# A change to a kernel

A Trainium2 kernel in raw Bass. Each change is traced through the code before it is run; then its result is given, and at the end why.

## The inputs

From the reference program:

~~~python
kernel_name = 'mk_cond_resid_d1_seqx_r4_2e2794'
_drawn_inputs = setup_inputs
def setup_inputs(seed: int=0):
    np.random.seed(seed)
    _w = jnp.asarray
    def _rec_inputs():
        import jax
        import jax.numpy as jnp
        _rk = jax.random.key(seed)
        x = 8.748e-05 + 1 * jax.random.normal(jax.random.fold_in(_rk, 1), (16, 256, 512), jnp.float32)
        _lenS = 256 - jax.random.randint(jax.random.fold_in(_rk, 7), (16,), 0, max(1, 256 // 4) + 1, jnp.int32)
        _lenS2 = 256 - jax.random.randint(jax.random.fold_in(_rk, 8), (16,), 0, max(1, 256 // 4) + 1, jnp.int32)
        cond_2048 = -9.80646e-05 + 1.00041 * jax.random.normal(jax.random.fold_in(_rk, 11), (16, 512), jnp.float32)
        return (x, cond_2048)
    x, cond_2048 = _rec_inputs()
    def _L0_cond_setup():
        import jax, jax.numpy as jnp
        import numpy as np
        DT = 0.01
        EPSILON = 0.08
        ALPHA = 0.7
        BETA = 0.8
        CLAMP = 20.0
        B, T, N = (64, 128, 512)
        def _derivative(q, p, drive, coupling, bias):
            i_couple = jnp.tanh(q) @ coupling.T
            dq = q - q ** 3 / 3.0 - p + drive + i_couple + bias
            dp = EPSILON * (q + ALPHA - BETA * p)
            return (dq, dp)
        def _rk4_step(q, p, drive, coupling, bias):
            dq1, dp1 = _derivative(q, p, drive, coupling, bias)
            dq2, dp2 = _derivative(q + 0.5 * DT * dq1, p + 0.5 * DT * dp1, drive, coupling, bias)
            dq3, dp3 = _derivative(q + 0.5 * DT * dq2, p + 0.5 * DT * dp2, drive, coupling, bias)
            dq4, dp4 = _derivative(q + DT * dq3, p + DT * dp3, drive, coupling, bias)
            q_next = q + DT / 6.0 * (dq1 + 2 * dq2 + 2 * dq3 + dq4)
            p_next = p + DT / 6.0 * (dp1 + 2 * dp2 + 2 * dp3 + dp4)
            q_next = jnp.clip(q_next, -CLAMP, CLAMP)
            p_next = jnp.clip(p_next, -CLAMP, CLAMP)
            return (q_next, p_next)
        key = jax.random.key(seed)
        k1, k2, k3, k4 = jax.random.split(key, 4)
        return {'q0': jax.random.normal(k1, (B, N), dtype=jnp.float32), 'p0': jax.random.normal(k2, (B, N), dtype=jnp.float32), 'input_drive_seq': jax.random.normal(k3, (B, T, N), dtype=jnp.float32), 'coupling': jax.random.normal(k4, (N, N), dtype=jnp.float32) * 0.01, 'bias': jnp.zeros((N,), dtype=jnp.float32)}
    _L0_cond_all = _L0_cond_setup()
    _L0_cond_in = {k: v for k, v in _L0_cond_all.items() if k in ('coupling', 'bias')}
    del _L0_cond_all
    return {'x': x, 'cond_2048': cond_2048, 'L0_cond_coupling': _L0_cond_in['coupling'], 'L0_cond_bias': _L0_cond_in['bias']}
def setup_inputs(seed=0):
    import zlib
    import numpy as np
    out = dict(_drawn_inputs(seed))
    spreads = {'L0_cond_bias': (0.0, 0.1)}
    factors = {}
    for name, (base, spread) in spreads.items():
        noise = np.random.default_rng([zlib.crc32(name.encode()), seed]).standard_normal(out[name].shape)
        drawn = base * np.exp(spread * noise) if base else spread * noise
        out[name] = jnp.asarray(drawn.astype(out[name].dtype))
    for name, factor in factors.items():
        out[name] = (out[name] * factor).astype(out[name].dtype)
    return out
~~~

## The kernel

This version passes the check below. Lines that stand in the diff are not repeated here, as marked.

~~~python
import concourse.bass as bass
from concourse import mybir
from contextlib import ExitStack
fp32 = mybir.dt.float32
fp16 = mybir.dt.float16
u32 = mybir.dt.uint32
ALU = mybir.AluOpType
ACT = mybir.ActivationFunctionType
# ... lines 9 to 17 stand in the diff
    J = N // P
    F = J * B
    K = 4
    CH = 4
    NCH = T // CH
    ROWS = B * CH
    SG = K * CH
    x_chunks = x.rearrange("b (c t) n -> c b t n", t=CH)
    out_chunks = out.rearrange("b (c t) (h jj n) -> c jj b t h n", t=CH, jj=2, n=P)
    ctx = ExitStack()
    with ctx:
        def sb(name, shape, dt=fp32):
            return ctx.enter_context(nc.sbuf_tensor(name, shape, dt))
        def pb(name, shape):
            return ctx.enter_context(nc.psum_tensor(name, shape, fp32))
        def sem(name):
            return ctx.enter_context(nc.semaphore(name))
        ident = sb("ident", [P, P])
        c_nat = sb("c_nat", [P, J, N])
        w_scaled = sb("w_scaled", [P, N])
        w_rest = sb("w_rest", [P, N])
        w_hi = sb("w_hi", [P, J, N], fp16)
        w_lo = sb("w_lo", [P, J, N], fp16)
# ... lines 41 to 48 stand in the diff
        x_nat = sb("x_nat", [ROWS, N])
        x_t = sb("x_t", [P, CH, F])
        x3 = sb("x3", [P, 3, F])
        drive3 = sb("drive3", [P, 3, F])
        y_t = sb("y_t", [P, F * CH])
        y_nat = sb("y_nat", [P, J // 2, P])
        q_in = sb("q_in", [P, K, F])
        q0 = sb("q0", [P, F])
        p_in = sb("p_in", [P, K, F])
# ... lines 58 to 64 stand in the diff
        base = sb("base", [P, K, F])
# ... lines 66 to 72 stand in the diff
        dq_twice = sb("dq_twice", [P, F])
# ... lines 74 to 80 stand in the diff
        y_ps = pb("y_ps", [P, J // 2, P])
        setup_ps = pb("setup_ps", [P, F + J])
        ident_zeroed, ident_ready = sem("ident_zeroed"), sem("ident_ready")
# ... lines 84 to 99 stand in the diff
                body(i, False, False)
            body(NCH - 1, False, True)
        block = ctx.enter_context(nc.Block())
        @block.sync
        def _(sp):
            sp.dma_start(c_nat[:, :, :], coupling.rearrange("(j p) m -> p j m", p=P)).then_inc(coupling_in, 16)
            sp.dma_start(cond_nat[:, :], cond).then_inc(cond_in, 16)
            sp.dma_start(bias_nat[:, :], bias.rearrange("(j p) -> j p", p=P)).then_inc(bias_in, 16)
            sp.dma_start(x_nat[:, :], x_chunks[0]).then_inc(x_in, 16)
            def chunk(i, first, last):
                if not last:
                    sp.wait_ge(x_turned, i + 1)
                if not first:
                    store(i - 1)
                    sp.wait_ge(y_stored, 32 * i)
                if not last:
                    sp.dma_start(x_nat[:, :], x_chunks[i + 1]).then_inc(x_in, 16)
            def store(c):
                sp.wait_ge(y_out_ready, c + 1)
                for jj in range(2):
                    sp.dma_start(out_chunks[c, jj], y_nat[jj * ROWS:(jj + 1) * ROWS, :, :]).then_inc(y_stored, 16)
            over_chunks(sp, chunk)
            store(NCH - 1)
            sp.wait_ge(y_stored, 32 * NCH)
        @block.tensor
        def _(pe):
            pe.wait_ge(ident_ready, 1)
            pe.wait_ge(cond_in, 16)
            for j in range(J):
                pe.transpose(setup_ps[:, j * B:(j + 1) * B], cond_nat[:, j * P:(j + 1) * P], ident[0:B, 0:B])
            pe.wait_ge(bias_in, 16)
            pe.transpose(setup_ps[:, F:F + J], bias_nat[:, :], ident[0:J, 0:J]).then_inc(setup_turned, 1)
            pe.wait_ge(coupling_in, 16)
            for k in range(J):
                if k >= 2:
                    pe.wait_ge(weights_taken, k - 1)
                for j in range(J):
                    last = pe.transpose(wt_ps[k % 2][:, j * P:(j + 1) * P], c_nat[:, j, k * P:(k + 1) * P], ident[:, :])
                last.then_inc(weights_turned, 1)
            def turn_x(c):
                for j in range(J):
                    last = pe.transpose(x_ps[:, j * ROWS:(j + 1) * ROWS], x_nat[:, j * P:(j + 1) * P],
                                        ident[0:ROWS, 0:ROWS])
                last.then_inc(x_turned, 1)
            def turn_y(c):
                pe.wait_ge(y_done, CH * (c + 1))
                for h in range(J // 2):
                    last = pe.transpose(y_ps[:, h, :], y_t[:, h * P:(h + 1) * P], ident[:, :])
                last.then_inc(y_turned, 1)
# ... lines 149 to 197 stand in the diff
                        step = CH * i + s
                        tanh_parts(SG * i + K * s + k, k, step)
                        if k == 2 and not (last and s == CH - 1):
                            act.wait_ge(drive_ready, step + 1)
                            if s == CH - 1:
                                act.wait_ge(x_turned, i + 2)
                            take_x(step + 1, (s + 1) % CH)
                        if s == 0 and k == 3 and not first:
                            take_y(i - 1)
            def take_y(c):
                act.wait_ge(y_turned, c + 1)
# ... lines 209 to 215 stand in the diff
            pool.wait_ge(ident_zeroed, 1)
            nc.gpsimd.affine_select(out=ident[:, :], in_=ident[:, :], compare_op=ALU.not_equal, fill=1.0, base=0,
                                    pattern=[[-1, P]], channel_multiplier=1).then_inc(ident_ready, 1)
            pool.wait_ge(top_of_rows, 1)
            nc.gpsimd.partition_all_reduce(c_top[:, 3:4], c_top[:, 2:3], P, bass.bass_isa.ReduceOp.max).then_inc(top_of_all, 1)
            pool.wait_ge(bias_ready, 1)
            def add_bias(step):
                pool.wait_ge(x_next, step + 1)
# ... lines 224 to 256 stand in the diff
        def _(dve):
            links = [0]
            def link(ins):
                links[0] += 1
                ins.then_inc(setup_chain, 1)
                dve.wait_ge(setup_chain, links[0])
            dve.wait_ge(coupling_in, 16)
            link(dve.tensor_reduce(c_top[:, 0:1], c_nat[:, :, :], AX.XY, ALU.max))
            link(dve.tensor_reduce(c_top[:, 1:2], c_nat[:, :, :], AX.XY, ALU.min))
# ... lines 266 to 371 stand in the diff
                    for k in range(K):
                        n = SG * i + K * s + k
                        step = CH * i + s
                        close(n, k)
                        if k < K - 1:
                            ahead(n + 1, k + 1, step)
                        elif not (last and s == CH - 1):
                            ahead(n + 1, 0, step + 1)
            over_chunks(dve, chunk)
            clip_q(K * T)
_INS = ["x", "cond_2048", "L0_cond_coupling", "L0_cond_bias"]
def kernel(**inputs):
    import numpy as _np
    import concourse.bacc as _bacc
    from concourse import mybir as _mybir
    from concourse.bass_utils import run_bass_kernel_spmd as _run
    nc = _bacc.Bacc("TRN2", target_bir_lowering=False, num_devices=1)
    arrays, args = {}, []
    for name in _INS:
        a = _np.ascontiguousarray(inputs[name])
        arrays[f"in_{name}"] = a
        args.append(nc.dram_tensor(f"in_{name}", a.shape, _mybir.dt.from_np(a.dtype), kind="ExternalInput").ap())
    shape = tuple(inputs["x"].shape)
    args.append(nc.dram_tensor("out_0", shape, _mybir.dt.float32, kind="ExternalOutput").ap())
    build(nc, *args)
    r = _run(nc, [arrays], core_ids=[0])
    return r.results[0]["out_0"]
~~~

## The check

Each version is built for the chip and then run in the instruction-level simulator with its race detector on. The run must end, and the outputs must be finite and agree with the reference within bounds. A version can fail by a data race, a semaphore race, a deadlock, NaN or inf, wrong values, a read of memory that it has not written, or a refusal by the build. The simulator fills memory that was never written with NaN and refuses most reads of bytes that still belong to an earlier tile.

## Change 1, to the kernel above

~~~diff
--- before.py
+++ after.py
@@ -9,9 +9,9 @@
 AX = mybir.AxisListType
 DT, EPSILON, ALPHA, BETA, CLAMP = 0.01, 0.08, 0.7, 0.8, 20.0
 LO = 2048.0
-STEP_H = [0.5 * DT, 0.5 * DT, DT, DT / 6]
-SCALE_OF = [0, 0, 1, 2]
 H3 = [0.5 * DT, DT, DT / 6]
+H_OF = [0, 0, 1, 2]
+G_TIMES = [H3[m] / H3[0] for m in H_OF]
 def build(nc, x, cond, coupling, bias, out):
     B, T, N = x.shape
     P = 128
@@ -41,8 +41,8 @@
         c_top = sb("c_top", [P, 4])
         inv_s = sb("inv_s", [P, 1])
         s_up = sb("s_up", [P, 1])
-        g_hi_scale = sb("g_hi_scale", [P, 3])
-        g_lo_scale = sb("g_lo_scale", [P, 3])
+        scales = sb("scales", [P, 4])
+        bounds = sb("bounds", [P, 2])
         cond_nat = sb("cond_nat", [B, N])
         bias_nat = sb("bias_nat", [J, P])
         bias3 = sb("bias3", [P, 3, F])
@@ -58,7 +58,7 @@
         p_new = sb("p_new", [P, F])
         t_hilo = sb("t_hilo", [P, J, 2, B], fp16)
         t_full = sb("t_full", [P, F])
-        t_hi_up = sb("t_hi_up", [P, F], fp16)
+        t_lo_top = sb("t_lo_top", [P, 2])
         q_sq = sb("q_sq", [P, F])
         cubic = sb("cubic", [P, F])
         q_drive3 = sb("q_drive3", [P, 3, F])
@@ -66,7 +66,7 @@
         pre = sb("pre", [P, K, F])
         part = sb("part", [P, F])
         leak = sb("leak", [P, K, F])
-        alpha2 = sb("alpha2", [P, 2, F])
+        alpha3 = sb("alpha3", [P, 3, F])
         p_off = sb("p_off", [P, 2, F])
         base_last = sb("base_last", [P, F])
         dq = sb("dq", [P, 3, F])
@@ -74,7 +74,8 @@
         dq_sum2 = sb("dq_sum2", [P, F])
         dq_sum = sb("dq_sum", [P, F])
         leak_twice = sb("leak_twice", [P, 2, F])
-        leak_sum = sb("leak_sum", [P, 3, F])
+        leak_sum = sb("leak_sum", [P, 4, F])
+        q_true = sb("q_true", [P, F])
         wt_ps = [pb("wt_ps0", [P, N]), pb("wt_ps1", [P, N])]
         g_ps = pb("g_ps", [P, J, 2, B])
         x_ps = pb("x_ps", [P, F * CH])
@@ -84,16 +85,21 @@
         coupling_in, cond_in, bias_in = sem("coupling_in"), sem("cond_in"), sem("bias_in")
         top_of_rows, top_of_all, setup_chain = sem("top_of_rows"), sem("top_of_all"), sem("setup_chain")
         weights_turned, weights_taken = sem("weights_turned"), sem("weights_taken")
-        setup_turned, bias_ready, p_start = sem("setup_turned"), sem("bias_ready"), sem("p_start")
+        setup_turned, bias_ready, scales_ready = sem("setup_turned"), sem("bias_ready"), sem("scales_ready")
         x_in, x_turned = sem("x_in"), sem("x_turned")
         y_turned, y_out_ready, y_stored = sem("y_turned"), sem("y_out_ready"), sem("y_stored")
         x_next, drive_ready, q_clipped, p_clipped = sem("x_next"), sem("drive_ready"), sem("q_clipped"), sem("p_clipped")
-        p_off_ready, y_done, pool_prev = sem("p_off_ready"), sem("y_done"), sem("pool_prev")
-        sums_ready, dq_doubled, leak_doubled, leak_sum_a = (sem("sums_ready"), sem("dq_doubled"), sem("leak_doubled"), sem("leak_sum_a"))
-        drives_added, step_sum, p_summed = sem("drives_added"), sem("step_sum"), sem("p_summed")
-        q_ready, leak_ready, th_hi, th_full = sem("q_ready"), sem("leak_ready"), sem("th_hi"), sem("th_full")
-        th_hi_up, th_lo, sq_ready, cubic_ready = sem("th_hi_up"), sem("th_lo"), sem("sq_ready"), sem("cubic_ready")
-        pre_ready, coupled, part_ready = sem("pre_ready"), sem("coupled"), sem("part_ready")
+        p_off_ready, q_drive_ready, q_unscaled = sem("p_off_ready"), sem("q_drive_ready"), sem("q_unscaled")
+        y_done, sum_chain, sums_ready = sem("y_done"), sem("sum_chain"), sem("sums_ready")
+        step_sum, p_summed = sem("step_sum"), sem("p_summed")
+        leak_ready, sq_ready, cubic_ready, pre_ready = (sem("leak_ready"), sem("sq_ready"), sem("cubic_ready"),
+                                                        sem("pre_ready"))
+        q_ready, th_hi, th_full, th_lo = ([sem(f"{name}{h}") for h in range(2)]
+                                          for name in ("q_ready", "th_hi", "th_full", "th_lo"))
+        coupled, part_ready = ([sem(f"{name}{h}") for h in range(2)] for name in ("coupled", "part_ready"))
+        HJ, HF = J // 2, F // 2
+        def half(t, h):
+            return t[:, h * HF:(h + 1) * HF].rearrange("p (j b) -> p j b", j=HJ)
         def over_chunks(eng, body):
             body(0, True, False)
             with eng.Fori(1, NCH - 1) as i:
@@ -149,49 +155,67 @@
             pe.wait_ge(x_in, 16)
             turn_x(0)
             pe.wait_ge(weights_taken, J)
+            def block_products(j, k, w, out_cols, t_cols, start=False, stop=False):
+                return pe.matmul(g_ps[:, j, out_cols, :], w[:, k, j * P:(j + 1) * P], t_hilo[:, k, t_cols, :],
+                                 start=start, stop=stop, skip_group_check=True)
             def couple(n):
-                pe.wait_ge(th_hi, n + 1)
-                for j in range(J):
-                    for k in range(J):
-                        pe.matmul(g_ps[:, j, 1, :], w_lo[:, k, j * P:(j + 1) * P], t_hilo[:, k, 0, :],
-                                  start=(j == 0 and k == 0), stop=False, skip_group_check=True)
-                pe.wait_ge(th_lo, n + 1)
-                for j in range(J):
-                    for k in range(J):
-                        last = pe.matmul(g_ps[:, j, :, :], w_hi[:, k, j * P:(j + 1) * P], t_hilo[:, k, :, :],
-                                         start=False, stop=(j == J - 1 and k == J - 1), skip_group_check=True)
-                last.then_inc(coupled, 1)
+                for h in range(2):
+                    pe.wait_ge(th_hi[h], n + 1)
+                    for j in range(J):
+                        for k in range(h * HJ, (h + 1) * HJ):
+                            block_products(j, k, w_lo, 1, 0, start=(j == 0 and k == 0))
+                for jh in range(2):
+                    for h in range(2):
+                        if jh == 0:
+                            pe.wait_ge(th_lo[h], n + 1)
+                        for j in range(jh * HJ, (jh + 1) * HJ):
+                            for k in range(h * HJ, (h + 1) * HJ):
+                                last = block_products(j, k, w_hi, slice(0, 2), slice(0, 2), stop=(k == J - 1))
+                    last.then_inc(coupled[jh], 1)
             def chunk(i, first, last):
                 for s in range(CH):
                     for k in range(K):
-                        if s == CH - 1 and k == 0 and not last:
+                        if s == CH - 1 and k == 1 and not last:
+                            pe.wait_ge(th_hi[0], SG * i + K * s + k + 1)
                             pe.wait_ge(x_in, 16 * (i + 2))
                         couple(SG * i + K * s + k)
                         if s == 0 and k == 2 and not first:
                             turn_y(i - 1)
-                        if s == CH - 1 and k == 0 and not last:
+                        if s == CH - 1 and k == 1 and not last:
                             turn_x(i + 1)
             over_chunks(pe, chunk)
             turn_y(NCH - 1)
         @block.scalar
         def _(act):
             act.preload_act_table(ACT.Tanh)
+            act.wait_ge(scales_ready, 1)
+            scale_regs = []
+            for m in range(4):
+                reg = act.alloc_register(f"scale{m}")
+                act.reg_load(reg, scales[0:1, m:m + 1].bitcast(u32))
+                scale_regs.append(reg)
+            one_over_s, s_h = scale_regs[0], scale_regs[1:]
             def take_x(step, s):
                 src = x_ps[:, s:F * CH:CH]
                 act.copy(x_t[:, s, :], src)
                 for m in range(3):
-                    last = act.mul(x3[:, m, :], src, H3[m])
+                    last = act.activation(x3[:, m, :], src, ACT.Copy, scale=s_h[m])
                 last.then_inc(x_next, 1)
             act.wait_ge(x_turned, 1)
             take_x(0, 0)
             def tanh_parts(n, k, step):
-                act.wait_ge(q_ready, n + 1)
-                q = q_in[:, k, :].rearrange("p (j b) -> p j b", j=J)
-                act.activation(t_hilo[:, :, 0, :], q, ACT.Tanh).then_inc(th_hi, 1)
-                act.activation(t_full[:, :], q_in[:, k, :], ACT.Tanh).then_inc(th_full, 1)
+                for h in range(2):
+                    act.wait_ge(q_ready[h], n + 1)
+                    act.activation(t_hilo[:, h * HJ:(h + 1) * HJ, 0, :], half(q_in[:, k, :], h), ACT.Tanh,
+                                   scale=one_over_s).then_inc(th_hi[h], 1)
+                    act.activation(t_full[:, h * HF:(h + 1) * HF], q_in[:, k, h * HF:(h + 1) * HF], ACT.Tanh,
+                                   scale=one_over_s).then_inc(th_full[h], 1)
                 if k == 0:
                     act.wait_ge(q_clipped, step + 1)
-                act.activation(q_sq[:, :], q0[:, :] if k == 0 else q_in[:, k, :], ACT.Square).then_inc(sq_ready, 1)
+                act.activation(q_sq[:, :], q0[:, :] if k == 0 else q_in[:, k, :], ACT.Square,
+                               scale=one_over_s).then_inc(sq_ready, 1)
+                if k == 0:
+                    act.activation(q_true[:, :], q0[:, :], ACT.Copy, scale=one_over_s).then_inc(q_unscaled, 1)
             def chunk(i, first, last):
                 for s in range(CH):
                     for k in range(K):
@@ -209,7 +233,10 @@
                 act.copy(y_nat[:, :, :], y_ps[:, :, :]).then_inc(y_out_ready, 1)
             over_chunks(act, chunk)
             act.wait_ge(y_stored, 32 * (NCH - 1))
+            act.wait_ge(q_clipped, T + 1)
+            act.activation(q_true[:, :], q0[:, :], ACT.Copy, scale=one_over_s).then_inc(q_unscaled, 1)
             take_y(NCH - 1)
+        LINKS = 10
         @block.gpsimd
         def _(pool):
             nc.gpsimd.memset(ident[:, :], 0.0).then_inc(ident_zeroed, 1)
@@ -224,33 +251,51 @@
                 pool.tensor_tensor(drive3[:, :, :], x3[:, :, :], bias3[:, :, :], ALU.add).then_inc(drive_ready, 1)
             add_bias(0)
             def finish_step(step, s):
-                pool.wait_ge(q_clipped, step + 2)
-                pool.tensor_tensor(y_t[:, s:F * CH:CH], q0[:, :], x_t[:, s, :], ALU.add).then_inc(y_done, 1)
+                pool.wait_ge(q_unscaled, step + 2)
+                pool.tensor_tensor(y_t[:, s:F * CH:CH], q_true[:, :], x_t[:, s, :], ALU.add).then_inc(y_done, 1)
             def chunk(i, first, last):
                 for s in range(CH):
                     step = CH * i + s
                     n = SG * i + K * s
+                    links = [0]
+                    def link(ins):
+                        links[0] += 1
+                        ins.then_inc(sum_chain, 1)
+                        return LINKS * step + links[0]
+                    def add(dst, a, b):
+                        return pool.tensor_tensor(dst, a, b, ALU.add)
                     pool.wait_ge(p_clipped, step + 1)
-                    pool.tensor_tensor(p_off[:, :, :], p_in[:, 0, :].unsqueeze(1).broadcast_to([P, 2, F]),
-                                       alpha2[:, :, :], ALU.add).then_inc(p_off_ready, 1)
+                    add(p_off[:, :, :], p_in[:, 0, :].unsqueeze(1).broadcast_to([P, 2, F]),
+                        alpha3[:, 0:2, :]).then_inc(p_off_ready, 1)
+                    pool.wait_ge(q_clipped, step + 1)
+                    pool.wait_ge(drive_ready, step + 1)
+                    add(q_drive3[:, :, :], drive3[:, :, :],
+                        q0[:, :].unsqueeze(1).broadcast_to([P, 3, F])).then_inc(q_drive_ready, 1)
+                    pool.wait_ge(leak_ready, n + 1)
+                    l0 = link(add(leak_sum[:, 0, :], leak[:, 0, :], alpha3[:, 2, :]))
                     if not (first and s == 0):
                         finish_step(step - 1, (s - 1) % CH)
                     pool.wait_ge(leak_ready, n + 2)
-                    pool.tensor_tensor(dq[:, 0, :], q_in[:, 1, :], q0[:, :], ALU.subtract)
-                    pool.tensor_tensor(leak_twice[:, 0, :], leak[:, 1, :], leak[:, 1, :], ALU.add).then_inc(leak_doubled, 1)
-                    pool.wait_ge(leak_doubled, 2 * step + 1)
-                    pool.tensor_tensor(leak_sum[:, 0, :], leak_twice[:, 0, :], leak[:, 0, :], ALU.add).then_inc(leak_sum_a, 1)
+                    d0 = link(pool.tensor_tensor(dq[:, 0, :], q_in[:, 1, :], q0[:, :], ALU.subtract))
+                    l1 = link(add(leak_twice[:, 0, :], leak[:, 1, :], leak[:, 1, :]))
+                    pool.wait_ge(sum_chain, l1)
+                    l2 = link(add(leak_sum[:, 1, :], leak_twice[:, 0, :], leak_sum[:, 0, :]))
                     pool.wait_ge(leak_ready, n + 3)
-                    pool.tensor_tensor(dq[:, 1, :], q_in[:, 2, :], q0[:, :], ALU.subtract).then_inc(dq_doubled, 1)
-                    pool.tensor_tensor(leak_twice[:, 1, :], leak[:, 2, :], leak[:, 2, :], ALU.add).then_inc(leak_doubled, 1)
-                    pool.wait_ge(dq_doubled, 2 * step + 1)
-                    pool.tensor_tensor(dq_twice[:, :], dq[:, 1, :], dq[:, 1, :], ALU.add).then_inc(dq_doubled, 1)
-                    pool.wait_ge(leak_doubled, 2 * step + 2)
-                    pool.tensor_tensor(leak_sum[:, 1, :], leak_twice[:, 1, :], leak_sum[:, 0, :], ALU.add)
-                    pool.wait_ge(dq_doubled, 2 * step + 2)
-                    pool.tensor_tensor(dq_sum2[:, :], dq_twice[:, :], dq[:, 0, :], ALU.add).then_inc(sums_ready, 1)
+                    d1 = link(pool.tensor_tensor(dq[:, 1, :], q_in[:, 2, :], q0[:, :], ALU.subtract))
+                    l3 = link(add(leak_twice[:, 1, :], leak[:, 2, :], leak[:, 2, :]))
+                    pool.wait_ge(sum_chain, l3)
+                    link(add(dq_twice[:, :], dq[:, 1, :], dq[:, 1, :]))
+                    d2 = link(add(leak_sum[:, 2, :], leak_twice[:, 1, :], leak_sum[:, 1, :]))
+                    pool.wait_ge(sum_chain, d2)
+                    link(add(dq_sum2[:, :], dq_twice[:, :], dq[:, 0, :]))
                     if not (last and s == CH - 1):
                         add_bias(step + 1)
+                    pool.wait_ge(leak_ready, n + 4)
+                    d3 = link(pool.tensor_tensor(dq[:, 2, :], q_in[:, 3, :], q0[:, :], ALU.subtract))
+                    add(leak_sum[:, 3, :], leak[:, 3, :], leak_sum[:, 2, :])
+                    pool.wait_ge(sum_chain, d3)
+                    add(dq_sum[:, :], dq_sum2[:, :], dq[:, 2, :]).then_inc(sums_ready, 1)
+                    assert links[0] == LINKS
             over_chunks(pool, chunk)
             finish_step(T - 1, CH - 1)
         @block.vector
@@ -266,106 +311,101 @@
             dve.scalar_tensor_tensor(c_top[:, 2:3], c_top[:, 1:2], -1.0, c_top[:, 0:1], ALU.mult,
                                      ALU.max).then_inc(top_of_rows, 1)
             dve.wait_ge(top_of_all, 1)
-            link(dve.tensor_scalar(inv_s[:, :], c_top[:, 3:4], 2.0 ** -100, None, ALU.max))
+            link(dve.tensor_scalar(inv_s[:, :], c_top[:, 3:4], H3[0], 2.0 ** -60, ALU.mult, ALU.max))
             link(dve.tensor_scalar(s_up[:, :].bitcast(u32), inv_s[:, :].bitcast(u32), 0x7F800000, None, ALU.bitwise_and))
             link(dve.tensor_scalar(inv_s[:, :], s_up[:, :], 2.0 ** -14, None, ALU.mult))
             link(dve.reciprocal(s_up[:, :], inv_s[:, :]))
             for m in range(3):
-                link(dve.tensor_scalar(g_hi_scale[:, m:m + 1], inv_s[:, :], H3[m], None, ALU.mult))
-                link(dve.tensor_scalar(g_lo_scale[:, m:m + 1], inv_s[:, :], H3[m] / LO, None, ALU.mult))
+                link(dve.tensor_scalar(scales[:, 1 + m:2 + m], s_up[:, :], H3[m], None, ALU.mult))
+            link(dve.tensor_scalar(bounds[:, 0:1], s_up[:, :], CLAMP, None, ALU.mult))
+            link(dve.tensor_scalar(bounds[:, 1:2], s_up[:, :], -CLAMP, None, ALU.mult))
+            dve.tensor_copy(scales[:, 0:1], inv_s[:, :]).then_inc(scales_ready, 1)
             dve.wait_ge(setup_turned, 1)
             for m in range(3):
                 bias_cols = setup_ps[:, F:F + J].unsqueeze(2).broadcast_to([P, J, B])
-                link(dve.tensor_scalar(bias3[:, m, :].rearrange("p (j b) -> p j b", j=J), bias_cols, H3[m], None, ALU.mult))
-            for m in range(2):
-                link(dve.memset(alpha2[:, m, :], H3[m] * EPSILON * ALPHA))
-            dve.tensor_copy(p_in[:, 0, :], setup_ps[:, 0:F]).then_inc(p_clipped, 1)
-            dve.tensor_copy(q_in[:, 0, :], setup_ps[:, 0:F]).then_inc(bias_ready, 1)
+                link(dve.tensor_scalar(bias3[:, m, :].rearrange("p (j b) -> p j b", j=J), bias_cols, scales[:, 1 + m:2 + m], None,
+                                       ALU.mult))
+            for m, a in enumerate((H3[0] * EPSILON * ALPHA, H3[1] * EPSILON * ALPHA, 6 * ALPHA)):
+                link(dve.memset(part[:, :], a))
+                link(dve.tensor_scalar(alpha3[:, m, :], part[:, :], s_up[:, 0:1], None, ALU.mult))
+            dve.tensor_scalar(p_in[:, 0, :], setup_ps[:, 0:F], s_up[:, 0:1], None, ALU.mult).then_inc(p_clipped, 1)
+            dve.tensor_scalar(q_in[:, 0, :], setup_ps[:, 0:F], s_up[:, 0:1], None, ALU.mult).then_inc(bias_ready, 1)
             for k in range(J):
                 dve.wait_ge(weights_turned, k + 1)
-                link(dve.tensor_scalar(w_scaled[:, :], wt_ps[k % 2][:, :], s_up[:, 0:1], None, ALU.mult))
+                link(dve.tensor_scalar(w_scaled[:, :], wt_ps[k % 2][:, :], H3[0], s_up[:, 0:1], ALU.mult, ALU.mult))
                 link(dve.tensor_copy(w_hi[:, k, :], w_scaled[:, :]))
                 link(dve.scalar_tensor_tensor(w_rest[:, :], w_hi[:, k, :], -1.0, w_scaled[:, :], ALU.mult, ALU.add))
                 dve.tensor_scalar(w_lo[:, k, :], w_rest[:, :], LO, None, ALU.mult).then_inc(weights_taken, 1)
                 dve.wait_ge(weights_taken, k + 1)
-            dve.sem_inc(q_ready, 1)
+            for h in range(2):
+                dve.sem_inc(q_ready[h], 1)
             def clip_q(n):
-                dve.wait_ge(q_ready, n + 1)
-                dve.tensor_scalar(q0[:, :], q_in[:, 0, :], CLAMP, -CLAMP, ALU.min, ALU.max).then_inc(q_clipped, 1)
+                dve.wait_ge(q_ready[1], n + 1)
+                dve.tensor_scalar(q0[:, :], q_in[:, 0, :], bounds[:, 0:1], bounds[:, 1:2], ALU.min,
+                                  ALU.max).then_inc(q_clipped, 1)
             def split_tanh(n):
-                dve.wait_ge(th_hi, n + 1)
-                dve.tensor_scalar(t_hi_up[:, :].rearrange("p (j b) -> p j b", j=J), t_hilo[:, :, 0, :], LO, None,
-                                  ALU.mult).then_inc(th_hi_up, 1)
-                dve.wait_ge(th_hi_up, n + 1)
-                dve.wait_ge(th_full, n + 1)
-                dve.scalar_tensor_tensor(t_hilo[:, :, 1, :], t_full[:, :].rearrange("p (j b) -> p j b", j=J), LO,
-                                         t_hi_up[:, :].rearrange("p (j b) -> p j b", j=J), ALU.mult,
-                                         ALU.subtract).then_inc(th_lo, 1)
+                for h in range(2):
+                    dve.wait_ge(th_full[h], n + 1)
+                    dve.tensor_tensor_reduce(t_hilo[:, h * HJ:(h + 1) * HJ, 1, :], half(t_full, h),
+                                             t_hilo[:, h * HJ:(h + 1) * HJ, 0, :], LO, 0.0, ALU.subtract, ALU.max,
+                                             t_lo_top[:, h:h + 1]).then_inc(th_lo[h], 1)
+            def take_leak(k, q):
+                dve.scalar_tensor_tensor(leak[:, k, :], p_in[:, k, :], -BETA, q, ALU.mult,
+                                         ALU.add).then_inc(leak_ready, 1)
+            def next_p(k):
+                return dve.scalar_tensor_tensor(p_in[:, k + 1, :], leak[:, k, :], H3[H_OF[k]] * EPSILON,
+                                                p_off[:, H_OF[k], :], ALU.mult, ALU.add)
+            def less_p(k):
+                dve.scalar_tensor_tensor(base[:, k, :], p_in[:, k, :], -H3[H_OF[k]], q_drive3[:, H_OF[k], :],
+                                         ALU.mult, ALU.add)
             def take_cubic(n, q):
                 dve.wait_ge(sq_ready, n + 1)
                 dve.scalar_tensor_tensor(cubic[:, :], q_sq[:, :], -3.0, q, ALU.add, ALU.mult).then_inc(cubic_ready, 1)
             def take_pre(k, base_k):
-                return dve.scalar_tensor_tensor(pre[:, k, :], cubic[:, :], -STEP_H[k] / 3.0, base_k, ALU.mult, ALU.add)
-            def take_leak(n, k, q):
-                return dve.scalar_tensor_tensor(leak[:, k, :], p_in[:, k, :], -BETA, q, ALU.mult, ALU.add).then_inc(leak_ready, 1)
-            def next_p(k):
-                return dve.scalar_tensor_tensor(p_in[:, k + 1, :], leak[:, k, :], STEP_H[k] * EPSILON,
-                                                p_off[:, SCALE_OF[k], :], ALU.mult, ALU.add)
-            def less_p(out_, k, m):
-                return dve.scalar_tensor_tensor(out_, p_in[:, k, :], -H3[m], q_drive3[:, m, :], ALU.mult, ALU.add)
+                dve.scalar_tensor_tensor(pre[:, k, :], cubic[:, :], -H3[H_OF[k]] / 3.0, base_k, ALU.mult,
+                                         ALU.add).then_inc(pre_ready, 1)
             def ahead(n, k, step):
+                q = q0[:, :] if k == 0 else q_in[:, k, :]
                 if k == 0:
                     clip_q(n)
                     dve.wait_ge(q_clipped, step + 1)
-                    dve.wait_ge(drive_ready, step + 1)
-                    q0_3 = q0[:, :].unsqueeze(1).broadcast_to([P, 3, F])
-                    dve.tensor_tensor(q_drive3[:, :, :], drive3[:, :, :], q0_3, ALU.add)
-                    take_leak(n, 0, q0[:, :])
-                    split_tanh(n)
-                    less_p(base[:, 0, :], 0, 0)
-                    dve.wait_ge(p_off_ready, step + 1)
-                    next_p(0)
-                    take_cubic(n, q0[:, :])
+                else:
+                    dve.wait_ge(q_ready[1], n + 1)
+                take_leak(k, q)
+                split_tanh(n)
+                if k == 0:
+                    dve.wait_ge(q_drive_ready, step + 1)
+                    less_p(0)
+                if k < K - 1:
+                    next_p(k)
+                    take_cubic(n, q)
                     dve.wait_ge(cubic_ready, n + 1)
-                    take_pre(0, base[:, 0, :]).then_inc(pre_ready, 1)
-                    less_p(base[:, 1, :], 1, 0)
-                elif k in (1, 2):
-                    dve.wait_ge(q_ready, n + 1)
-                    take_leak(n, k, q_in[:, k, :])
-                    split_tanh(n)
-                    next_p(k)
-                    take_cubic(n, q_in[:, k, :])
-                    dve.wait_ge(cubic_ready, n + 1)
-                    take_pre(k, base[:, k, :]).then_inc(pre_ready, 1)
-                    less_p(base[:, k + 1, :], k + 1, SCALE_OF[k + 1])
+                    take_pre(k, base[:, k, :])
+                    less_p(k + 1)
                 else:
-                    dve.wait_ge(q_ready, n + 1)
-                    take_leak(n, 3, q_in[:, 3, :])
-                    dve.tensor_tensor(dq[:, 2, :], q_in[:, 3, :], q0[:, :], ALU.subtract)
-                    split_tanh(n)
+                    take_cubic(n, q)
                     dve.wait_ge(sums_ready, step + 1)
-                    dve.tensor_tensor(dq_sum[:, :], dq_sum2[:, :], dq[:, 2, :], ALU.add)
-                    dve.tensor_tensor(leak_sum[:, 2, :], leak[:, 3, :], leak_sum[:, 1, :], ALU.add).then_inc(drives_added, 1)
-                    take_cubic(n, q_in[:, 3, :])
-                    dve.wait_ge(cubic_ready, n + 1)
                     dve.scalar_tensor_tensor(base_last[:, :], dq_sum[:, :], 1.0 / 3.0, base[:, 3, :], ALU.mult,
                                              ALU.add).then_inc(step_sum, 1)
-                    dve.scalar_tensor_tensor(p_new[:, :], leak_sum[:, 2, :], DT * EPSILON / 6.0, p_off[:, 1, :],
+                    dve.scalar_tensor_tensor(p_new[:, :], leak_sum[:, 3, :], DT * EPSILON / 6.0, p_in[:, 0, :],
                                              ALU.mult, ALU.add).then_inc(p_summed, 1)
                     dve.wait_ge(step_sum, step + 1)
-                    take_pre(3, base_last[:, :]).then_inc(pre_ready, 1)
+                    take_pre(3, base_last[:, :])
                     dve.wait_ge(p_summed, step + 1)
-                    dve.tensor_scalar(p_in[:, 0, :], p_new[:, :], CLAMP, -CLAMP, ALU.min, ALU.max).then_inc(p_clipped, 1)
+                    dve.tensor_scalar(p_in[:, 0, :], p_new[:, :], bounds[:, 0:1], bounds[:, 1:2], ALU.min,
+                                      ALU.max).then_inc(p_clipped, 1)
             def close(n, k):
-                dve.wait_ge(pre_ready, n + 1)
-                dve.wait_ge(coupled, n + 1)
-                m = SCALE_OF[k]
-                v = lambda t: t.rearrange("p (j b) -> p j b", j=J)
-                dve.scalar_tensor_tensor(v(part[:, :]), g_ps[:, :, 1, :], g_lo_scale[:, m:m + 1], v(pre[:, k, :]),
-                                         ALU.mult, ALU.add).then_inc(part_ready, 1)
-                dve.wait_ge(part_ready, n + 1)
-                dve.scalar_tensor_tensor(v(q_in[:, (k + 1) % K, :]), g_ps[:, :, 0, :], g_hi_scale[:, m:m + 1],
-                                         v(part[:, :]), ALU.mult, ALU.add).then_inc(q_ready, 1)
+                js = lambda h: slice(h * HJ, (h + 1) * HJ)
+                for h in range(2):
+                    dve.wait_ge(coupled[h], n + 1)
+                    if h == 0:
+                        dve.wait_ge(pre_ready, n + 1)
+                    dve.scalar_tensor_tensor(half(part, h), g_ps[:, js(h), 1, :], G_TIMES[k] / LO,
+                                             half(pre[:, k, :], h), ALU.mult, ALU.add).then_inc(part_ready[h], 1)
+                for h in range(2):
+                    dve.wait_ge(part_ready[h], n + 1)
+                    dve.scalar_tensor_tensor(half(q_in[:, (k + 1) % K, :], h), g_ps[:, js(h), 0, :], G_TIMES[k],
+                                             half(part, h), ALU.mult, ALU.add).then_inc(q_ready[h], 1)
             ahead(0, 0, 0)
             def chunk(i, first, last):
                 for s in range(CH):
~~~

### Trace

1. Hunks in order.
 - Constants: `H_OF`, `G_TIMES` replace `STEP_H`, `SCALE_OF`.
 - Buffers: `scales`, `bounds`, `t_lo_top`, `alpha3`, `leak_sum` (4 rows), `q_true` come in; `g_hi_scale`, `g_lo_scale`, `t_hi_up`, `alpha2` go.
 - Semaphores: `q_ready`, `th_hi`, `th_full`, `th_lo`, `coupled`, `part_ready` become pairs; `sum_chain`, `scales_ready`, `q_drive_ready`, `q_unscaled` come in; `th_hi_up`, `p_start`, `pool_prev`, `dq_doubled`, `leak_doubled`, `leak_sum_a` and `drives_added` go.
 - PE: `couple` split by halves over the one tensor `g_ps`; `turn_x` moves to k == 1.
 - ACT: register scales, half tanh, `q_true`.
 - Pool: `q_drive3` and all step sums.
 - DVE: state scaled by S, `tensor_tensor_reduce`, pointer bounds, halved `close`.

2. Does the scaling keep the values? `inv_s` is a power of two taken from H3[0] times the top weight, times 2^-14, and `s_up` is its reciprocal. `w_scaled` is W * H3[0] * S, below 2^15, inside fp16. The next q needs S * h * (W tanh) = (h / H3[0]) * g, which is `G_TIMES[k]`. Square uses `scale=one_over_s`, so (q²-3) times scaled q gives scaled cubic. `x3`, `bias3`, the bounds and `alpha3` all carry S. For p, `alpha3[:, 2, :]` is 6·ALPHA·S, and times DT·EPSILON/6 gives DT·EPSILON·ALPHA·S, so `p_in[:, 0, :]` in place of `p_off[:, 1, :]` is right. Values close.

3. Counts. Pool links per step: l0, d0, l1, l2, d1, l3, dq_twice, d2, dq_sum2, d3 = 10 = `LINKS`. Step 0 ends at 10, step 255 at 2560. `q_unscaled`: `finish_step(0)` waits 2, met by the k == 0 activation of step 1; `finish_step(255)` waits 257, met by 256 in-loop increments plus the final one. That final one waits `q_clipped` 257, given by `clip_q(K * T)`, which waits `q_ready[1]` 1025 = 1 + 1024. No cycle is seen.

4. Pool chain: `wait_ge(sum_chain, l1)` covers l0 for `leak_sum[:, 1, :]`; l3 covers d1 for `dq_twice`; d2 covers `dq_twice` for `dq_sum2`; d3 covers `dq_sum2` and `leak_sum[:, 2, :]`. Each reads bytes already waited for. `q_drive_ready` follows the p_off add and the same-lane Pool instruction order, and DVE waits on it before `less_p(0)` and `next_p(0)`.

5. Reuse of `q_true`: ACT rewrites it after `q_clipped` step+2. DVE reaches that clip only past `sums_ready` step+1, which Pool raises after `finish_step(step - 1)`. It closes. `q0` is rewritten after ACT's read of it, since later `sq_ready` increments are from the same FIFO.

6. Accumulation bits in `g_ps`: `start` is true only at h = 0, j = 0, k = 0, the first matmul into the bank. The `w_hi` products then overwrite column 0 at k = 0 and add onto column 1. Partial sums survive.

7. Who may touch the `g_ps` bank at once? Its size is 4 * 2 * 16 fp32 = 512 bytes, one bank. For n = 0, PE runs jh = 0, then `last.then_inc(coupled[jh], 1)` raises `coupled[0]` to 1 and PE goes straight on with j = 2, 3. DVE in `close` waits `coupled[0]` >= 1 and `pre_ready` >= 1, then reads `g_ps[:, js(0), 1, :]`. `coupled[1]` is waited on only before the second part. So the DVE read and eight PE matmuls into the same bank, all four quadrants, are not ordered. Columns are disjoint (j 0..1 against j 2..3), but the Trainium skill's PSUM page says a different address in the same bank and quadrant still collides, and calls for guarding by bank × quadrant. `coupled` in the old code rose once, after the last matmul.

8. Is there a second overlap at the step's end? `q_ready[0]` rises after the h = 0 write of q_in. ACT then makes `th_hi[0]`, and PE begins `w_lo` products of n + 1 into column 1. DVE's h = 1 instruction may still read `g_ps[:, 2:4, 0, :]`. Bytes are disjoint again: column 0 is rewritten only after `th_lo[0]`, issued behind that DVE read. The bank is the same and no wait separates the two engines. In a middle trip the pattern repeats for every n.

9. DVE's own read after write. Old `split_tanh` ended with `dve.wait_ge(th_hi_up, n + 1)`, raised by a DVE instruction behind `take_leak`, so it also covered `leak[:, k, :]`. Now the order for k = 1 is: `take_leak(k, q)` writes `leak[:, 1, :]` with `leak_ready`; two `tensor_tensor_reduce` wait on `th_full[h]`, raised by ACT from `q_ready[h]`; then `next_p(1)` reads `leak[:, 1, :]`. Does some wait imply the leak write? `th_full` depends only on q, and `leak_ready` is waited on only by Pool, whose results for this stage DVE does not await. For k = 0 the added `q_drive_ready` comes from `q_clipped` and `drive_ready`, ahead of Pool's wait for `leak_ready`. So no semaphore orders this pair. The Trainium skill's VectorE page says DRAIN does not make same-engine read-after-write safe; it also reports that an intervening DVE op removed the stale read, so a value error is unlikely, while an unordered pair remains for a race detector.

10. Neighbouring DVE pairs: `take_pre` follows a wait on `cubic_ready`, which lies behind `next_p` and `less_p(0)`; `less_p(k + 1)` reads p_in behind the same wait; the final q reads `part` behind `part_ready[h]`. These close.

11. New operands: fp32 pointer scalars `bounds` and `scales` are SBUF [P, 1], with matching dtypes; each DVE PSUM instruction has one PSUM input. `scales` columns 1..3 are linked and column 0 raises `scales_ready` before ACT loads registers. Builder handling of a register scale and `tensor_tensor_reduce` is not settled by these lines.

12. `turn_x` at k == 1: x_ps was last read by `take_x` for s = 3, issued on ACT at s = 2, k = 2, well before the `th_hi[0]` wait of s = 3, k = 1. It closes.

13. Weighing: arithmetic, counts and buffer reuse hold. Two unordered pairs remain: the leak write against `next_p` on DVE, met first at the initial `ahead(0, 0, 0)`, and the PE writes against DVE reads in the `g_ps` bank, met at n = 0 in `close`. Both are present on every schedule as missing orderings, and both fall under a data race. Remaining doubt is whether the detector counts disjoint columns or in-order DVE pairs.

Verdict before the run: it fails with a data race (chance of passing: 27 in 100).

### Result

The version failed with a data race.

~~~text
RaceCondition: Single-core race (core 0)
READ(leak) without proper synchronization with prior op WRITE(leak) which is DVE instruction #42, but this READ is only synchronized with DVE instructions through #41.
Prior Instruction I-2961 : DVE TensorScalarPtr wait:S[q_clipped]>=1 out=[dt.float32@leak_set:[[256, 128], [1, 64]]] in=[dt.float32@p_in_set:[[256, 128], [1, 64]], -0.8, dt.float32@q0_set:[[64, 128], [1, 64]]] op0=AluOpType.mult reverse0=False op1=AluOpType.add reverse1=False apply_transpose=False is_tensor_scalar_addr=False is_scalar_tensor_tensor=True is_tensor_tensor_scan=False negate_second_output=False  update:S[leak_ready]++1
Current Instruction I-2968 : DVE TensorScalarPtr out=[dt.float32@p_in_set+64:[[256, 128], [1, 64]]] in=[dt.float32@leak_set:[[256, 128], [1, 64]], 0.0004, dt.float32@p_off_set:[[128, 128], [1, 64]]] op0=AluOpType.mult reverse0=False op1=AluOpType.add reverse1=False apply_transpose=False is_tensor_scalar_addr=False is_scalar_tensor_tensor=True is_tensor_tensor_scan=False negate_second_output=False 
~~~

## Trying a fix

Step 9 found this. The prior write I-2961 is `take_leak(0, q)`, DVE #42; the current read I-2968 is `next_p(0)`, covered only through #41, as the removed `th_hi_up` wait no longer helps. The repair needs a DVE wait on `leak_ready` before `next_p(k)`, which mends k = 0, 1 and 2 together.

~~~diff
--- before.py
+++ after.py
@@ -378,4 +378,5 @@
                     less_p(0)
                 if k < K - 1:
+                    dve.wait_ge(leak_ready, n + 1)
                     next_p(k)
                     take_cubic(n, q)
~~~

`take_leak` raises `leak_ready` once per n, so count n + 1 is exactly the write that `next_p(k)` reads. It precedes the wait in the DVE queue, so no deadlock arises. Other DVE pairs lie behind `cubic_ready`, `part_ready` or `step_sum`. The main risk is step 7: PE and DVE share the `g_ps` bank on disjoint columns, which a check by bank would refuse and a check by bytes would accept. Unproven values add a smaller doubt. Chance of passing: 73 in 100.

The patched version failed with a data race.

~~~text
PsumBankConflict: PSUM bank conflict (core 0): DVE READ(g_ps) and the earlier PE WRITE(g_ps) both use PSUM bank 2, partitions 0-31, and nothing orders them: the earlier instruction is PE instruction #57 and engine DVE is only synchronized with PE instructions through #49. Two engines may not access one 2048-byte PSUM bank within the same 32-partition quadrant at the same time, reads included and whether or not their bytes overlap (here partitions 0-127 on PE and 0-127 on DVE): the bank is one single-ported RAM per partition and the hardware does not arbitrate. On trn2 the NEFF runs to completion and NRT reports TRAINIUM_NC_ERROR_TYPE_PSUM_COLLISION (NRT_EXEC_COMPLETED_WITH_ERR, code 1004), a colliding read can return corrupted data and a colliding Activation or DVE write is mostly dropped; measured for every pairing of a PE write, an Activation read or write and a DVE read or write in one block, clean across quadrants and across banks. Order the two with a semaphore wait, or put them on different banks. (neuron-cc's scheduler fences such pairs, in a pass concourse does not run; Tile 
~~~

### A second try, on top of the first

The first fault is gone; the message, cut after "Tile", shows the hidden one of steps 7 and 8. DVE reads `g_ps` in `close` after `coupled[0]`, knowing PE through #49, while #57, eight `w_hi` products later for j = 2, 3, writes the same bank 2. The early increment `last.then_inc(coupled[jh], 1)` set it off. The slip recurs at n + 1: `q_ready[0]` lets PE start `w_lo` products for every j while DVE still reads half 1. A repair needs one bank for each output half, which keeps the early `coupled[0]`, with `start` at each bank's first product, and a PE wait on `q_ready[1]` before half 1 is rewritten. A shape of 16 * 2 * 16 fp32 is 2048 bytes, so each tensor fills a bank. Waiting on both `coupled` counts would cure only by dropping the overlap.

~~~diff
--- before.py
+++ after.py
@@ -78,5 +78,5 @@
         q_true = sb("q_true", [P, F])
         wt_ps = [pb("wt_ps0", [P, N]), pb("wt_ps1", [P, N])]
-        g_ps = pb("g_ps", [P, J, 2, B])
+        g_ps = [pb("g_ps0", [P, N // (2 * B), 2, B]), pb("g_ps1", [P, N // (2 * B), 2, B])]
         x_ps = pb("x_ps", [P, F * CH])
         y_ps = pb("y_ps", [P, J // 2, P])
@@ -157,5 +157,5 @@
             pe.wait_ge(weights_taken, J)
             def block_products(j, k, w, out_cols, t_cols, start=False, stop=False):
-                return pe.matmul(g_ps[:, j, out_cols, :], w[:, k, j * P:(j + 1) * P], t_hilo[:, k, t_cols, :],
+                return pe.matmul(g_ps[j // HJ][:, j % HJ, out_cols, :], w[:, k, j * P:(j + 1) * P], t_hilo[:, k, t_cols, :],
                                  start=start, stop=stop, skip_group_check=True)
             def couple(n):
@@ -163,6 +163,8 @@
                     pe.wait_ge(th_hi[h], n + 1)
                     for j in range(J):
+                        if h == 0 and j == HJ:
+                            pe.wait_ge(q_ready[1], n + 1)
                         for k in range(h * HJ, (h + 1) * HJ):
-                            block_products(j, k, w_lo, 1, 0, start=(j == 0 and k == 0))
+                            block_products(j, k, w_lo, 1, 0, start=(j % HJ == 0 and k == 0))
                 for jh in range(2):
                     for h in range(2):
@@ -397,14 +399,13 @@
                                       ALU.max).then_inc(p_clipped, 1)
             def close(n, k):
-                js = lambda h: slice(h * HJ, (h + 1) * HJ)
                 for h in range(2):
                     dve.wait_ge(coupled[h], n + 1)
                     if h == 0:
                         dve.wait_ge(pre_ready, n + 1)
-                    dve.scalar_tensor_tensor(half(part, h), g_ps[:, js(h), 1, :], G_TIMES[k] / LO,
+                    dve.scalar_tensor_tensor(half(part, h), g_ps[h][:, 0:HJ, 1, :], G_TIMES[k] / LO,
                                              half(pre[:, k, :], h), ALU.mult, ALU.add).then_inc(part_ready[h], 1)
                 for h in range(2):
                     dve.wait_ge(part_ready[h], n + 1)
-                    dve.scalar_tensor_tensor(half(q_in[:, (k + 1) % K, :], h), g_ps[:, js(h), 0, :], G_TIMES[k],
+                    dve.scalar_tensor_tensor(half(q_in[:, (k + 1) % K, :], h), g_ps[h][:, 0:HJ, 0, :], G_TIMES[k],
                                              half(part, h), ALU.mult, ALU.add).then_inc(q_ready[h], 1)
             ahead(0, 0, 0)
~~~

DVE reads bank half 0 while PE writes only half 1, and each half is rewritten only after its last read: half 0 through `th_hi[0]`, half 1 through the new wait. The initial `sem_inc` serves n = 0, so no deadlock shows. With one bank each, the PSUM tensors need at most seven of eight banks. Each bank gets its own `start`, so sums survive. Unproven values and later trips leave some doubt. Chance of passing: 80 in 100.

The patched version passed the check.

The run confirms the patched version under the check; it was not run on a chip. The patch cures both faults and keeps the early `coupled[0]`. It makes PE hold its first half 1 products until `q_ready[1]`. The first try's list of waits over the other DVE pairs was not complete: the clip into `p_in[:, 0, :]` reads `p_new` behind `p_summed`, and the k = 0 reads of `q0` stand behind `q_clipped`. The second try's "would cure only by dropping the overlap" is false: waiting on both `coupled` counts leaves the n + 1 conflict. No run tested the `q_ready[1]` wait alone. No other place to mend shows.

## Why change 1 failed

The rule behind the first message: a DVE read of bytes that an earlier DVE instruction wrote needs a semaphore wait covering that write, or an explicit drain between the two. Before the change, `dve.wait_ge(th_hi_up, n + 1)` gave that cover, since a DVE instruction issued after `take_leak` raised it. The second message and the Trainium skill's PSUM page give the other rule: two engines on one bank and quadrant need an order, whether or not bytes overlap. Before the change, one `coupled` increment after the last matmul gave it for the reported pair.

On a chip this pair is probably harmless. The Trainium skill's VectorE page demands a semaphore for same-engine read-after-write, but also measured that one intervening DVE op removed the stale read. Here two reduces and `less_p(0)` intervene. That is an observation, not a guarantee; not run.

That paragraph concerns the leak pair. The bank conflict is likely real on a chip, where such accesses are not arbitrated.

The trace in hindsight. The forecast was right. Steps 9 and 7 decided it: the first run reported the leak pair and the second the `g_ps` bank pair. One detail of step 9 is false: "Old `split_tanh` ended with `dve.wait_ge(th_hi_up, n + 1)`"; that wait stood between its two DVE instructions, which leaves the cover of leak as described. Step 4 also misplaces one cover: the Pool add into `leak_sum[:, 3, :]` is issued before `pool.wait_ge(sum_chain, d3)`, so its read of `leak_sum[:, 2, :]` is covered by the earlier wait for `d2`, not by `d3`; the step's conclusion stands. Step 10's cover of `take_pre` by `cubic_ready` is false for k = 3, where DVE waits on `step_sum` instead; a DVE instruction issued after `take_cubic` raises it, so that pair closes too. The runs settle both doubts of step 13: the checker counts in-order DVE pairs and disjoint columns of one bank. Step 8's overlap was not reported by itself; the patched version orders it too. Step 11 left builder handling open; the build went through.

To carry over. When a change deletes a same-engine helper instruction together with its semaphore wait, list every earlier write on that engine which the wait also covered, and check that each later read still has a wait or an explicit drain reaching past that write. When it splits the completion signal of PSUM data that two engines touch, check that the halves lie in different banks or in different quadrants, or that a wait still orders the accesses. Check also that an engine that writes a bank × quadrant again waits for the other engine's last read there.
